# A change to a kernel

A Trainium2 kernel in raw Bass. Each change is traced through the code before it is run; then its result is given, and at the end why.

## The inputs

The reference program's inputs, by name, type and shape:

~~~text
x: float32 [6250, 256]
src: int32 [100000]
dst: int32 [100000]
L0_gnn_W1: float32 [6, 256, 256]
L0_gnn_b1: float32 [6, 256]
L0_gnn_g1: float32 [6, 256]
L0_gnn_be1: float32 [6, 256]
L0_gnn_W2: float32 [6, 256, 256]
L0_gnn_b2: float32 [6, 256]
L0_gnn_g2: float32 [6, 256]
L0_gnn_be2: float32 [6, 256]
L0_mix_kln_weight: float32 [8, 1, 32]
L0_mix_kln_bias: float32 [8, 1, 32]
L0_mix_vln_weight: float32 [8, 1, 32]
L0_mix_vln_bias: float32 [8, 1, 32]
L0_ffn_Wr: float32 [256, 8]
L0_ffn_br: float32 [8]
L0_ffn_W1: float32 [8, 256, 256]
L0_ffn_b1: float32 [8, 256]
L0_ffn_g1: float32 [8, 256]
L0_ffn_be1: float32 [8, 256]
L0_ffn_m1: float32 [8, 256]
L0_ffn_v1: float32 [8, 256]
L0_ffn_W2: float32 [8, 256, 256]
L0_ffn_b2: float32 [8, 256]
L0_ffn_g2: float32 [8, 256]
L0_ffn_be2: float32 [8, 256]
L0_ffn_m2: float32 [8, 256]
L0_ffn_v2: float32 [8, 256]
L0_ffn_Wo: float32 [8, 256, 256]
L0_ffn_bo: float32 [8, 256]
~~~

## The kernel

This version passes the check below. Parts that the changes do not touch are left out, as marked.

~~~python
from contextlib import ExitStack
import concourse.bass as bass
from concourse import mybir
ACT = mybir.ActivationFunctionType
ALU = mybir.AluOpType
AX = mybir.AxisListType
I16 = mybir.dt.int16
U16 = mybir.dt.uint16
BF16 = mybir.dt.bfloat16
FP8 = mybir.dt.float8e4
F32 = mybir.dt.float32
F32R = mybir.dt.float32r
I32 = mybir.dt.int32
N = 6250
C = 256
E = 100000
LAYERS = 6
HEADS = 8
EXPERTS = 8
NB = 49
# ... lines 21 to 25 left out
GN = CH * NG
GW = 125
GJ = 17
NGW = GN // GW
NGU = NGW * GJ
# ... lines 31 to 37 left out
WIN = 5
NWT = -((GN - N) // (128 * WIN))
NR = (NGU + 127) // 128
NWA = NWT + NR
# ... lines 42 to 48 left out
FC = 512
# ... lines 50 to 53 left out
class Lane:
# ... lines 55 to 59 left out
    def wait(self, *tokens):
        for t in tokens:
# ... lines 62 to 64 left out
            if self.waited.get(sem.name, 0) < value:
# ... lines 66 to 76 left out
    def dma(self, slot, out, in_, *tokens):
        self.wait(*tokens)
        sem = slot.sem
        slot.n += 16
        self.code.append(lambda e: e.dma_start(out, in_).then_inc(sem, 16))
        return (sem, slot.n)
# ... lines 83 to 105 left out
def tt(q, out, a, b, op, *w):
    return q.do(lambda e: e.tensor_tensor(out, a, b, op=op), *w)
# ... lines 108 to 117 left out
def copy(q, out, a, *w):
    return q.do(lambda e: e.tensor_copy(out, a), *w)
def act(q, out, a, func, bias, scale, *w):
    return q.do(lambda e: e.activation(out, a, func, bias=bias, scale=scale), *w)
def acopy(q, out, a, *w):
    return q.do(lambda e: e.activation(out, a, ACT.Copy), *w)
# ... lines 124 to 127 left out
def memset(q, out, v, *w):
    return q.do(lambda e: e.memset(out, v), *w)
def mm(q, out, lhsT, rhs, start, stop, *w):
    q.quiet(lambda e: e.matmul(out, lhsT, rhs, start=start, stop=stop, skip_group_check=True), *w)
def mmd(q, out, lhsT, rhs, start, stop, *w):
    return q.do(lambda e: e.matmul(out, lhsT, rhs, start=start, stop=stop, skip_group_check=True), *w)
def tr(q, out, a, ident, *w):
    return q.do(lambda e: e.transpose(out, a, ident), *w)
def bcast(ap, axis, shape):
    return ap.unsqueeze(axis).to_broadcast(shape)
# ... lines 138 to 143 left out
def gnn_program(nc, x, src, dst, gW1, gb1, gg1, gbe1, gW2, gb2, gg2, gbe2,
                klw, klb, vlw, vlb, fWr, fbr, fW1, fb1, fg1, fbe1, fm1, fv1,
                fW2, fb2, fg2, fbe2, fm2, fv2, fWo, fbo, out):
    ctx = ExitStack()
    def sb(name, shape, dt, scope=ctx):
        return scope.enter_context(nc.sbuf_tensor(name, shape, dt))
# ... lines 150 to 163 left out
    PS = ctx.enter_context(nc.psum_tensor("PS", [128, 8, 512], F32))
    V, A, T, G, S = (Lane(sem(n)) for n in ("v_m", "a_m", "t_m", "g_m", "s_m"))
    slots = {}
    def slot(name):
        if name not in slots:
            slots[name] = Slot(sem("d_" + name))
        return slots[name]
# ... lines 171 to 174 left out
    ident = sb("ident", [128, 128], F32)
# ... lines 176 to 181 left out
    gdst = sb("gdst", [128, NGU], F32, mid)
    gsrc = sb("gsrc", [128, NGU], I32, mid)
    iog = sb("iog", [128, GW], F32, mid)
    after = ExitStack()
    GH = [None, None, sb("GH2", [128, 2, C], F32R, after)]
    SG = [sb(f"SG{i}", [128, GW], F32R, after) for i in range(NS_H)]
    after.close()
    scal = sb("scal", [128, 2, NWT * 128], BF16, mid)
# ... lines 190 to 193 left out
    SG0 = [sb("SG00", [128, GW], F32R, first)]
    used = 4 * (2 * 2 * C + 2 * C + GW)
# ... lines 196 to 198 left out
    SG0 += [sb(f"SG0{i}", [128, GW], F32R, first) for i in (1, 2)]
# ... lines 200 to 213 left out
    ti = sb("ti", [128, NWT, 128], I32, xs)
    blk = sb("blk", [128, NWT, 128], I32, xs)
# ... lines 216 to 246 left out
    ok = sb("ok", [128, NWT, 128], F32, edg)
    code = sb("code", [128, NWT, 128], F32, edg)
    slo = sb("slo", [128, NWT, 128], F32, edg)
    key = sb("key", [128, NWT, 128], U16, edg)
    eq = [sb(f"eq{i}", [128, NWT, 128], BF16, edg) for i in range(3)]
    b23 = sb("b23", [128, 2 * NWT + NR], F32, edg)
# ... lines 253 to 265 left out
    zw = sb("zw", [GW, C], F32, win)
# ... lines 267 to 275 left out
    z3L = sb("z3L", [128, 2, 500], F32R, t3)
# ... lines 277 to 344 left out
    t_thi = G.do(lambda e: e.iota(thi[:, 0:NWT, :], [[128 * WIN, NWT], [WIN, 128]], base=GN, channel_multiplier=0))
    t_thg = G.do(lambda e: e.iota(thi[:, NWT:NWA, :], [[128, NR], [1, 128]], base=0, channel_multiplier=0))
    t_w5i = G.do(lambda e: e.iota(w5i[:, 0:NWT], [[128 * WIN, NWT]], base=GN, channel_multiplier=WIN))
# ... lines 348 to 357 left out
    t_th = copy(V, thr[:, 0:NWT, :], thi[:, 0:NWT, :], t_thi)
    t = window_of(thi[:, NWT:NWA, :], t_thg)
    t_th = tsc(V, thr[:, NWT:NWA, :], thi[:, NWT:NWA, :], float(GW), None, ALU.mult, None, t)
    t_mcf = copy(V, mcf[:, :], mcol[:, :], t_mcol)
    rows = pkd[0:128 * ROWS].rearrange("(r q) -> r q", q=128)
    t_less = [None, None]
    def count_rows(k):
        t = tsc(V, less[k % 2][:, :, :], thr[:, :, :], mcf[:, k:k + 1], None, ALU.is_gt, None, t_mcf, t_th, t_less[k % 2])
        for c in range(NWA):
            t_less[k % 2] = mmd(T, PS[:, 0, c:c + 1], less[k % 2][:, c, :], oneb[:, :], k == 0 and c == 0,
# ... lines 368 to 378 left out
    t_r1 = copy(V, rowi[:, 0, :], PS[:, 0, 0:NWA], t_cnt1)
    t_ones = memset(V, ones[:, :], 1.0)
    t_pad = memset(V, hhi[96:128, NB - 1, :].bitcast(F32), 0.0)
    t_id = tsc(V, ident[:, :], diff[:, :], 0.0, None, ALU.is_equal, None, t_diff)
    t_idb = copy(V, idb[:, :], ident[:, :], t_id)
    t = window_of(rw[:, 1, :], copy(V, rw[:, 1, :], rw[:, 0, :], t_rw))
    t_w5 = tsc(V, w5i[:, NWT:NWA], rw[:, 1, :], float(GW), None, ALU.mult, None, t, t_w5i)
# ... lines 386 to 388 left out
    t_iog = copy(V, iog[:, :], ii[:, 0:GW], t_ii)
# ... lines 390 to 392 left out
    def fetch_x(g):
        u, b0 = g % 3, GB * g
        use = x_tok.get(("use", g - 3))
# ... lines 396 to 402 left out
    def norm_a(g, V=V, G=G):
# ... lines 404 to 408 left out
        b = slice(b0, b0 + GB)
        t = tsc(V, va[:, b], mv[:, b, 1], 1e-5, None, ALU.add, None, t)
        x_tok["rs", g] = tt(G, rs[:, b], va[:, b], half[:, 0:GB], ALU.pow, t, t_half)
    def norm_b(g, V=V, A=A, S=S, scale=None):
        u, b0 = g % 3, GB * g
        b = slice(b0, b0 + GB)
# ... lines 415 to 430 left out
    def norm_c(g, A=A):
        b0 = GB * g
        if g < NB // GB - 1:
            return acopy(A, hhi[:, b0:b0 + GB, :], XN[:, b0:b0 + GB, :], x_tok["xn", g])
        acopy(A, hhi[:, b0:b0 + GB - 1, :], XN[:, b0:b0 + GB - 1, :], x_tok["xn", g])
        return acopy(A, hhi[0:LASTB, NB - 1, :], XN[0:LASTB, NB - 1, :], t_pad)
# ... lines 437 to 458 left out
    t = tt(V, dd[:, :, :], e1[:, :, :], bcast(w5i[:, :], 2, [128, NWA, 128]), ALU.is_lt, t, t_w5)
    t = red(V, cnt2[:, :], dd[:, :, :], ALU.add, t)
    t = stt(V, off[:, :], PS[:, 0, 0:NWA], 128.0, cnt2[:, :], ALU.mult, ALU.add, t)
    t = copy(V, rowi[:, 1, :], off[:, :], t)
    t = tsc(V, rowi[:, 1, :], rowi[:, 1, :], 3, None, ALU.logical_shift_right, None, t)
    t_r2 = tt(V, rowi[:, 1, NWT:NWA], rowi[:, 1, NWT:NWA], rw[:, 2, :], ALU.add, t, t_rw)
# ... lines 465 to 471 left out
    DD, E2 = dd[:, 0:NWT, :], e2[:, 0:NWT, :]
    t = tsc(V, e1[:, :, :], e2[:, :, :], 8191, None, ALU.bitwise_and, None, t_e2)
    t_dda = tt(V, dd[:, :, :], e1[:, :, :], bcast(w5i[:, :], 2, [128, NWA, 128]), ALU.subtract, t)
# ... lines 475 to 482 left out
    t_gs = copy(V, gs[:, :, :], e2[:, NWT:NWA, :], t_e2s)
    ev = [None, None]
    j = 0
    for what, tw, to, n_ in ((slo, t_slo, scal[:, 0, :], 128 * NWT), (code, t_code, scal[:, 1, :], 128 * NWT),
                             (gs, t_gs, gsrc, NGU), (dd[:, NWT:NWA, :], t_dda, gdst, NGU)):
        for a in range(0, n_, 256):
            b = min(a + 256, n_)
            for k in range(a, b, 128):
                r = min(128, b - k)
                t = tr(T, PS[:, 2 + j % 2, k - a:k - a + r], what[0:r, k // 128, :], ident[0:r, 0:r], tw, t_id, ev[j % 2])
            ev[j % 2] = acopy(A, to[:, a:b], PS[:, 2 + j % 2, 0:b - a], t)
            j += 1
    for m in range(2):
        t = tr(T, PS[:, 1, 120 * m:120 * (m + 1)], prm[:, 128 * m:128 * (m + 1)], ident[0:120, 0:120], t_prm, t_id)
    t_pT = acopy(A, pT[:, :, :].rearrange("p a b -> p (a b)"), PS[:, 1, 0:240], t)
    t_b2 = tsc(V, b23[:, 0:NWT], dd[:, 0:NWT, 127], float(WIN), None, ALU.is_lt, None, t_dda)
    t = tsc(V, lastr[:, 1, :], dd[:, NWT:NWA, 127], float(GW), None, ALU.is_lt, None, t_dda)
    t_b1 = tt(V, b23[:, 2 * NWT:2 * NWT + NR], lastr[:, 0, :], lastr[:, 1, :], ALU.mult, t, t_last)
    t = tsc(V, ok[:, :, :], DD, -1.0, 6.0, ALU.max, ALU.min, t_code)
    t_key = stt(V, key[:, :, :], e2[:, 0:NWT, :], 8.0, ok[:, :, :], ALU.mult, ALU.add, t, t_e2s)
    t_eq = [None] * 3
    for j in range(1, 11):
        i = j % 3
        t = tt(V, eq[i][:, :, 0:128 - j], key[:, :, j:128], key[:, :, 0:128 - j], ALU.is_equal, t_key, t_eq[i])
        for bank, a, b in ((4, 0, 4), (5, 4, NWT)):
            t_eq[i] = mmd(T, PS[:, bank, 0:128 * (b - a)].rearrange("p (w q) -> p w q", q=128)[:, :, 0:128 - j], idb[:, :],
                          eq[i][:, a:b, 0:128 - j], j == 1, j == 10, t, t_idb)
    for bank, a, b in ((4, 0, 4), (5, 4, NWT)):
        t = red(V, b23[:, NWT + a:NWT + b], PS[:, bank, 0:128 * (b - a)].rearrange("p (w q) -> p w q", q=128)[:, :, 0:127],
                ALU.add, t_eq[10 % 3])
    t = tsc(V, b23[:, NWT:2 * NWT], b23[:, NWT:2 * NWT], 4.0, None, ALU.is_ge, None, t)
    t = red(V, bad[:, 2:3], b23[:, :], ALU.add, t, t_b2, t_b1, t_bad)
    t = red(V, bad[:, 3:4], bad[:, 0:3], ALU.add, t)
    t = mmd(T, PS[0:1, 0, 16:17], bad[:, 3:4], ones[:, 0:1], True, True, t, t_r2, t_ones)
# ... lines 517 to 525 left out
    def mixer(V, A, T, G, S, mem, bank, tag, *ready):
        xq, xc, sq, th, hm, bm, vwb, KV = (mem[k] for k in ("xq", "xc", "sq", "th", "hm", "bm", "vwb", "KV"))
        t1c, t1r, kbr = mem["t1c"], mem["t1r"], mem["kbr"]
        use = {}
# ... lines 530 to 533 left out
        def sums_fetch(b):
            u, r = b % 2, rows_of(b)
            tok["x", b] = S.dma(slot(f"xq{tag}{u}"), xq[u][0:r, :], xnd[128 * b:128 * b + r, :], use.get(("x", u)), *ready)
        def sums_a(b):
            u, r = b % 2, rows_of(b)
            xh = xq[u][0:r, :].rearrange("p (h d) -> p h d", d=32)
            full = [r, HEADS, 32]
            m_, v_, s_, q_ = (hm[0:r, i, :] for i in range(4))
            t = red(V, m_, xh, ALU.add, tok["x", b], V.last())
            t = tsc(V, m_, m_, 1.0 / 32.0, None, ALU.mult, None, t)
            t = use["x", u] = tt(V, xc[0:r, :, :], xh, bcast(m_, 2, full), ALU.subtract, t)
            tok["sq"] = act(A, sq[0:r, :, :], xc[0:r, :, :], ACT.Square, 0.0, 1.0, t, tok.get("v"))
        def sums_v(b):
# ... lines 547 to 550 left out
            t2 = tsc(V, s_, half[0:r, 0:HEADS], -1.0, None, ALU.mult, None, t)
            tok["root"] = tt(G, s_, v_, s_, ALU.pow, t2)
# ... lines 553 to 561 left out
        def sums_t(b):
            u, r = b % 2, rows_of(b)
            t, q_ = tok["q"], hm[0:r, 3, :]
            tok["t", b] = tt(V, th[u][0:r, :, 0:128].rearrange("p m (h d) -> p m h d", d=32),
                             xc[0:r, :, :].rearrange("p (m h) d -> p m h d", h=4),
                             bcast(q_.rearrange("p (m h) -> p m h", h=4), 3, [r, 2, 4, 32]), ALU.mult, t, use.get(("t", u)))
        def sums_b(b, start_, stop_):
            u, r = b % 2, rows_of(b)
            for m in range(2):
                use["t", u] = mmd(T, PS[:, bank, 129 * m:129 * m + 129], th[u][0:r, m, 0:128], th[u][0:r, m, 0:129],
                                  start_ and m == 0, stop_ and m == 1, tok["t", b], tok["ones"])
            tok["sum"] = use["t", u]
        def keep(first_):
            for m in range(2):
                for to, at_ in ((KV[:, m, :], PS[:, bank, 129 * m:129 * m + 128]),
                                (t1c[:, m:m + 1], PS[:, bank, 129 * m + 128:129 * m + 129])):
                    if first_:
                        t = copy(V, to, at_, tok["sum"])
                    else:
                        t = tt(V, to, at_, to, ALU.add, tok["sum"], tok["T2"])
            tok["T2"] = t
        def products_fetch():
# ... lines 584 to 588 left out
            for i, p in enumerate((vlw, vlb)):
                S.dma(slot("mix" + tag), vwb[:, i, :, :].rearrange("p a b -> p (a b)"),
                      bcast(p.rearrange("h o d -> (h o d)"), 0, [128, C]), *w)
            tok["par"] = S.dma(slot("mix" + tag), kbr.rearrange("p a b -> p (a b)"), klb.rearrange("h o d -> o (h d)"))
        def products():
            vw, vb = vwb[:, 0, :, :], vwb[:, 1, :, :]
            for m in range(2):
                t_r = tr(T, PS[0:1, bank, 128 * m:128 * (m + 1)], t1c[:, m:m + 1], ident[:, :], tok["T2"])
            t = tt(V, t1r, PS[0:1, bank, 0:256].rearrange("p (m d) -> p m d", m=2), vw[0:1, :, :], ALU.mult, t_r, tok["par"])
            t = stt(V, t1r, vb[0:1, :, :], float(N), t1r, ALU.mult, ALU.add, t)
            for m in range(2):
                t_rk = mmd(T, PS[:, bank, 256 + 128 * m:256 + 128 * (m + 1)], kbr[:, m, :], t1r[:, m, :], True, True, t)
            for m in range(2):
# ... lines 602 to 606 left out
                tok["KV"] = tt(V, k_, k_, ident[:, :], ALU.add, t)
# ... lines 608 to 610 left out
        def out_fetch_x(b):
            u, r = b % 2, rows_of(b)
            tok["x", b] = S.dma(slot(f"xq{tag}{u}"), xq[u][0:r, :], xnd[128 * b:128 * b + r, :], use.get(("o", u)), tok["KV"])
# ... lines 614 to 618 left out
        def out_a(b):
            u, r = b % 2, rows_of(b)
            for m in range(2):
                t = tr(T, PS[:, bank, 128 * m:128 * m + r], xq[u][0:r, 128 * m:128 * (m + 1)], ident[0:r, 0:r],
                       tok["x", b], use["bank"])
            use["o", u] = t
            tok["xnT", b] = use["bank"] = acopy(A, xnT[u][:, :, 0:r],
                                                PS[:, bank, 0:256].rearrange("p (m n) -> p m n", m=2)[:, :, 0:r], t,
                                                use.get(("mm", u)))
        def out_b(b):
            u, r = b % 2, rows_of(b)
            for m in range(2):
                t = mmd(T, PS[0:r, bank, 128 * m:128 * (m + 1)], xnT[u][:, m, 0:r], KV[:, m, :], True, True, tok["xnT", b],
                        use["bank"])
            use["mm", u] = t
# ... lines 634 to 638 left out
    def expert_weights(V, A, S, st_, hi, lo, tag, *ready):
        use = [None, None]
        def piece(e_, j):
            w = (fW1, fW2, fWo)[j]
            t = S.dma(slot("fst" + tag), st_[:, :, :], w[e_].rearrange("(k p) m -> p k m", p=128), use[0], *ready)
            def split():
                t1 = acopy(A, hi[:, :, :], st_[:, :, :], t, use[1], *ready)
                t2 = use[0] = tt(V, lo[:, :, :], st_[:, :, :], hi[:, :, :].bitcast(F32), ALU.subtract, t1, use[1])
                S.dma(slot("fsw" + tag), whd[e_, j], hi[:, :, :].bitcast(F32), t1)
                use[1] = S.dma(slot("fsw" + tag), wld[e_, j], lo[:, :, :].bitcast(F32), t2)
            return split
        return piece
    def short_windows():
        V, A, T, G, S = (Lane(sem(n)) for n in ("v_w", "a_w", "t_w", "g_w", "s_w"))
# ... lines 653 to 663 left out
        def high_weights():
            w_tok[0] = acopy(A, Wh[:, :, :], wst[:, :, :], w_dma[0], w_use[0])
        def low_weights():
            t = w_tok[0]
            w_tok[0] = tt(V, Wl[:, :, :], wst[:, :, :], Wh[:, :, :].bitcast(F32), ALU.subtract, t, w_use[0])
# ... lines 669 to 671 left out
        def first_h(q, *w):
            e_ = min(2 * q + 2, NB)
            r = 128 if e_ < NB else LASTB
            t = tt(G, hlo[0:r, 2 * q:e_, :], XN[0:r, 2 * q:e_, :], hhi[0:r, 2 * q:e_, :].bitcast(F32), ALU.subtract, t_pd, *w)
# ... lines 676 to 682 left out
        def one_hots(i, g):
            u = (13 * i + g) % 2
            w0, np_ = 50 * i + 4 * g, min(2, 25 - 2 * g)
            for x_, (dst_, width) in enumerate(((LB[u], 128), (RB[u], CODES))):
                full = [128, np_, width, 2]
                what = scal[:, x_, w0:w0 + 2 * np_].rearrange("p (g x) -> p g x", x=2)
                lr_tok[u] = tt(V, dst_[:, 0:np_, :, :], bcast(iot2[:, 0:width, :], 1, full), bcast(what, 2, full),
                               ALU.is_equal, lr_free[u])
        def build_pair(i, j):
            u = (13 * i + j // 2) % 2
            bank = 6 + (25 * i + j) % 2 if i else (6, 7, 0, 1, 2, 3)[j % 6]
            for x_ in range(2):
                t_m = mmd(T, PS[:, bank, CODES * x_:CODES * (x_ + 1)], LB[u][:, j % 2, :, x_], RB[u][:, j % 2, :, x_],
# ... lines 696 to 704 left out
        def build_end(i):
            d = d0 = GN + HC * i
            while d < d0 + HC:
                e_ = min(d0 + HC, (d // 128 + 1) * 128)
                seg = A8[i % 2][:, d // 128, d - d0:e_ - d0]
                t = add8(V, seg, seg, ident[:, d % 128:d % 128 + e_ - d], pair_tok[i])
# ... lines 711 to 716 left out
        def cast(view, nb, n, eng, *tw):
            u = ring_n[0] % RING
            ring_n[0] += 1
            dst_ = U[:, u, 0:nb * n]
            if len(view.shape) == 4:
                dst_ = dst_.rearrange("p (b h d) -> p b h d", b=nb, d=HC)
            else:
                dst_ = dst_.rearrange("p (b d) -> p b d", b=nb)
            return u, (acopy if eng is A else copy)(eng, dst_, view, *tw, ring_free[u])
        def products(u, t, blocks, n, bank, first, last):
            for k, b in enumerate(blocks):
                rhs = U[:, u, k * n:(k + 1) * n]
                for m in range(2):
                    for i, h in enumerate((hhi, hlo)):
                        o = PS[:, bank + m, 0:n]
                        end_ = k == len(blocks) - 1 and i == 1
                        tok = (mmd if end_ and m == 1 else mm)(
# ... lines 734 to 737 left out
        def split3(to, m, xa, xb, n, halves, *w):
            for k in range(2):
                for j, (l_, r_) in enumerate(((Wh, xa), (Wl, xa), (Wh, xb))):
                    t = (mmd if k == 1 and j == 2 else mm)(
                        T, to, l_[:, k, 128 * m:128 * (m + 1)], r_[:, k, 0:n], k == 0 and j == 0,
                        k == 1 and j == 2, *w, halves[k])
            return t
        zs_free = [None]
        mlp_free = [None, None]
        def mlp1_a(ch):
# ... lines 748 to 750 left out
            if ch["bank"] is None:
                view = ZT[:, :, ch["d0"]:ch["d0"] + n]
                t = acopy(A, zsH[:, :, 0:n], view, ch["agg"], zs_free[0])
                ch["zs"] = tt(V, lo[:, :, 0:n], view, zsH[:, :, 0:n].bitcast(F32), ALU.subtract, t)
                return
            bank = ch["bank"]
            for m in range(2):
                t = acopy(A, zsH[:, m, 0:n], PS[:, bank + m, 0:n], ch["agg"], zs_free[0])
                t = tt(V, lo[:, m, 0:n], PS[:, bank + m, 0:n], zsH[:, m, 0:n].bitcast(F32), ALU.subtract, t)
# ... lines 760 to 762 left out
        def mlp1_b(ch):
            n = ch["n"]
            xa, xb = ch["x"]
            ch["z1"] = [split3(mlp1_out(ch, m), m, xa, xb, n, [ch["zs"]] * 2, w_tok[0], *(mlp_free if ch["l"] == 0 else mlp_free[m:m + 1]))
# ... lines 767 to 777 left out
        gat = dict(tok={}, mm=[None] * NS_H, bank=None, zt=None, self_=None, zw=None, turn=[None, None])
        def gather_layer(l, table, *ready):
# ... lines 780 to 782 left out
            gat["mm"] = [None] * NS_H
# ... lines 784 to 786 left out
            def fetch(u):
                if u < NGU:
                    g = u % ns
                    row_tok[u] = G.gather(slot(f"gat{g}"), gs_[g], table, gsrc[:, u:u + 1], N, split_tok.get(u - ns), *ready)
            def split(u):
                if u < NGU:
                    g, s_ = u % ns, u % NS_H
                    hi, lo = hs[s_][:, 0, :], hs[s_][:, 1, :]
                    tsc(V, oh[s_][:, :], iog[:, :], gdst[:, u:u + 1], None, ALU.is_equal, None, gat["mm"][s_], *ready)
                    t = acopy(A, hi, gs_[g], row_tok[u], gat["mm"][s_], *ready)
                    split_tok[u] = tt(V, lo, gs_[g], hi.bitcast(F32), ALU.subtract, t, gat["mm"][s_])
            def own_rows(w):
                if w < NGW:
                    gat["self_"] = S.dma(slot("zw"), zw[:, :], table[GW * w:GW * (w + 1), :], gat["zw"], *ready)
# ... lines 801 to 808 left out
            def product(u):
                w, j = divmod(u, GJ)
                s_ = u % NS_H
                gat["mm"][s_] = t = mmd(T, PS[0:GW, bank, 0:2 * C], oh[s_][:, :], hs[s_][:, :, :].rearrange("p a c -> p (a c)"),
# ... lines 813 to 815 left out
                if j == GJ - 1:
                    t = tt(V, zw[:, :], PS[0:GW, bank, 0:C], zw[:, :], ALU.add, t, gat["self_"])
                    gat["sum"] = tt(V, zw[:, :], PS[0:GW, bank, C:2 * C], zw[:, :], ALU.add, t)
            def turn_w(w):
                for m in range(2):
                    t = tr(T, PS[:, bank, GW * m:GW * (m + 1)], zw[:, 128 * m:128 * (m + 1)], ident[0:GW, 0:GW], gat["sum"])
                gat["zw"] = t
                own_rows(w + 1)
                gat["bank"] = acopy(A, ZT[:, :, GW * w:GW * (w + 1)],
                                    PS[:, bank, 0:2 * GW].rearrange("p (m n) -> p m n", m=2), t, *ready)
                per = 2 if l == 0 else 4
                if w % per == per - 1:
                    i = w // per
                    groups.append(dict(d0=GW * per * i, n=GW * per, i=(NHC if l == 0 else NDC) + i, l=l, bank=None, agg=gat["bank"],
# ... lines 830 to 835 left out
        def keep_busy(n, *w):
            for _ in range(n):
                mm(T, PS[:, 0, 0:128], ident[:, :], ident[:, :], True, True, *w)
# ... lines 839 to 914 left out
        for l in range(LAYERS):
# ... lines 916 to 921 left out
            def turn(q):
# ... lines 923 to 925 left out
                nb = e_ - 2 * q
                for k in range(nb):
                    for m in range(2):
                        a = 128 * (2 * q + k)
                        t = tr(T, PS[0:r, bank, 256 * k + 128 * m:256 * k + 128 * (m + 1)], ZT[:, m, a:a + r], ident[:, :],
                               relu_tok[q if q < 2 else q // 2 + 1], bank_free[bank])
                view = PS[0:r, bank, 0:256 * nb].rearrange("p (b c) -> p b c", b=nb)
                t = acopy(A, hhi[0:r, 2 * q:e_, :], view, t)
                t = tt(V, hlo[0:r, 2 * q:e_, :], view, hhi[0:r, 2 * q:e_, :].bitcast(F32), ALU.subtract, t)
# ... lines 935 to 937 left out
                rows = Gr[0:r, 2 * (q % 2):2 * (q % 2) + nb, :]
                t = tt(G, rows, hhi[0:r, 2 * q:e_, :].bitcast(F32), hlo[0:r, 2 * q:e_, :].bitcast(F32), ALU.add, t,
                       gat["turn"][q % 2], *strm_ready)
                to = hd[256 * q:256 * q + r * nb, :]
                gat["turn"][q % 2] = S.dma(slot(f"hw{q % 2}"), to.rearrange("(b p) c -> p b c", b=nb), rows, t)
# ... lines 943 to 982 left out
            for i, ch in enumerate(chunks):
# ... lines 984 to 986 left out
                units += [dict(ch=ch, k=k, blocks=b, first=k == 0, last=k == len(mine) - 1) for k, b in enumerate(mine)]
            def cast_unit(w):
                ch, k, blocks = w["ch"], w["k"], w["blocks"]
                i, n, b0, nb = ch["i"], ch["n"], blocks[0], len(blocks)
                if l == 0:
                    on_act = k % 2 == 1
                    w["u"], w["t"] = cast(A8[i % 2][:, b0:b0 + nb, :], nb, n, A if on_act else V, a8_tok[i])
# ... lines 994 to 999 left out
                s_, o = tile["slot"], b0 % NTB
                view = At[s_][:, 0:nh, o:o + nb, :].rearrange("p h b d -> p b h d") if nh > 1 else At[s_][:, 0, o:o + nb, :]
                w["u"], w["t"] = cast(view, nb, n, V if i == 0 or k % (3 if l < 3 else 2) == 0 else A, tile["t"])
# ... lines 1003 to 1007 left out
                    s_, b0, ch = tile["slot"], tile["b0"], tile["ch"]
# ... lines 1009 to 1031 left out
            for idx in range(len(units) + LEAD):
# ... lines 1033 to 1038 left out
                ch["agg"] = products(w["u"], w["t"], w["blocks"], ch["n"], ch["bank"], w["first"], w["last"])
# ... lines 1040 to 1056 left out
                while g_steps and (g_all - len(g_steps)) * (g_to - g_from) < g_all * (n - g_from + 1):
# ... lines 1058 to 1060 left out
                    g_done = [gat["bank"], *[t for t in gat["mm"] if t], V.last()] if not g_steps else None
# ... lines 1062 to 1116 left out
            def second_prep(c):
# ... lines 1118 to 1121 left out
                if c == 0:
                    two[c] = []
                    for m in range(2):
                        t_h = copy(V, xa[:, m, 0:n], ZT[:, m, d0:d0 + n], t[m], *buf_free[c])
                        two[c].append(tt(V, xb[:, m, 0:n], ZT[:, m, d0:d0 + n], xa[:, m, 0:n].bitcast(F32), ALU.subtract, t_h,
# ... lines 1127 to 1129 left out
                t = copy(V, xa[:, :, 0:n], ZT[:, :, d0:d0 + n], t, *buf_free[c % 3])
                two[c] = [tt(q, xb[:, m, 0:n], ZT[:, m, d0:d0 + n], xa[:, m, 0:n].bitcast(F32), ALU.subtract, t,
# ... lines 1132 to 1136 left out
            for c in range(n2):
# ... lines 1138 to 1142 left out
                tm = [split3(PS[:, banks[p] + m, 0:n], m, xa, xb, n, two[c], w_tok[0], *bk_free[p]) for m in range(2)]
# ... lines 1144 to 1170 left out
    def any_graph():
        V, A, T, G, S = (Lane(sem(n)) for n in ("v_s", "a_s", "t_s", "g_s", "s_s"))
        for q in (V, A, T, G, S):
            q.wait(*pro_end)
        qs = {k: sem("q_" + k) for k in ("pool", "pe", "tr", "S", "mm", "z", "go", "rows", "old", "gat0", "zat0", "sct0", "gat1", "zat1", "sct1")}
# ... lines 1176 to 1202 left out
        t2 = G.do(lambda e: e.iota(tri[:, :], [[0, 1]], base=N, channel_multiplier=1))
        t_lm = tsc(V, lm[:, :], lmi[:, :], 0.0, None, ALU.is_lt, None, t)
        t_trf = copy(V, trf[:, :], tri[:, :], t2)
# ... lines 1206 to 1209 left out
        def emit_edges(l, t_hd):
# ... lines 1211 to 1233 left out
            def pe(e):
                with e.Fori(0, NEC):
                    e.wait_ge(qs["pe"], 1)
                    e.sem_clear(qs["pe"])
                    e.transpose(PS[0:EC, 0, 0:EC], cf[:, 0:1].to_broadcast([EC, EC]), ident[0:EC, 0:EC]).then_inc(qs["tr"], 1)
                    e.wait_ge(qs["S"], 1)
                    e.sem_clear(qs["S"])
                    e.wait_ge(qs["rows"], 1)
                    e.sem_clear(qs["rows"])
                    e.matmul(PS[0:EC, 1, 0:C], SM[:, :], Gt[:, :], start=True, stop=True).then_inc(qs["mm"], 1)
            def dve(e):
# ... lines 1245 to 1248 left out
                with e.Fori(0, NEC) as i:
# ... lines 1250 to 1254 left out
                    e.wait_ge(qs["tr"], 1)
                    e.sem_clear(qs["tr"])
                    step(e.tensor_scalar(SM[:, :], PS[0:EC, 0, 0:EC], cf[:, 0:1], None, op0=ALU.is_equal), 4)
                    e.sem_inc(qs["S"], 1)
                    step(e.tensor_tensor(SL[:, :], SM[:, :], lm[:, :], op=ALU.mult), 5)
                    step(e.tensor_reduce(dup[:, :], SL[:, :], axis=AX.X, op=ALU.max), 6)
                    step(e.tensor_tensor(wf[:, :], trf[:, :], cf[:, :], op=ALU.subtract), 7)
                    step(e.scalar_tensor_tensor(wi[:, :], wf[:, :], dup[:, 0:1], cf[:, :], op0=ALU.mult, op1=ALU.add), 8)
                    e.wait_ge(qs["mm"], 1)
                    e.sem_clear(qs["mm"])
# ... lines 1265 to 1268 left out
                    e.wait_ge(qs["go"], 1)
                    e.sem_clear(qs["go"])
                    e.sem_clear(chain)
            self_sem = qs_chain
            G.quiet(pool)
            T.quiet(pe)
            V.quiet(dve)
            return memset(V, dup[:, :], 0.0)
        qs_chain = sem("q_chain")
        def mlp(Wt, bias, src_of, store):
            for c in range(NCH):
                n = min(CH, N - CH * c)
                rhs, tw = src_of(c, n)
                for m in range(2):
                    for k in range(2):
                        t = mmd(T, PS[:, 4 + m, 0:n], Wt[:, k, 128 * m:128 * (m + 1)], rhs[:, k, 0:n], k == 0, k == 1,
                                tw, A.last())
                for m in range(2):
                    t_e = act(A, ZT[:, m, CH * c:CH * c + n], PS[:, 4 + m, 0:n], ACT.Identity, pT[:, m, bias:bias + 1], 1.0, t)
                    V.do(lambda e, m=m, c=c, n=n: e.bn_stats(stS[:, m, c, :], ZT[:, m, CH * c:CH * c + n]), t_e, V.last())
                store(c, n, t_e)
        def bn(gi, bi):
            for m in range(2):
                t = V.do(lambda e, m=m: e.bn_aggr(mvS[:, m, :], stS[:, m, :, :].rearrange("p a b -> p (a b)")), V.last())
            t = tsc(V, veS[:, :], mvS[:, :, 1], 1e-5, None, ALU.add, None, t)
            t = rsqrt(V, G, bnS[:, :], veS[:, :], half[:, 0:2], t2S[:, :], t, A.last())
            t = tt(V, bnS[:, :], bnS[:, :], pT[:, :, gi], ALU.mult, t)
            t = tt(V, t2S[:, :], mvS[:, :, 0], bnS[:, :], ALU.mult, t)
            return tt(V, bnB[:, :], pT[:, :, bi], t2S[:, :], ALU.subtract, t)
        for l in range(LAYERS):
            for i, w in enumerate((gW1, gW2)):
                t_W = S.dma(slot("W_s"), W[i][:, :, :], w[l].rearrange("(k p) m -> p k m", p=128), T.last())
            t_z = emit_edges(l, t_hd)
            def from_zd(c, n):
                for m0 in range(0, n, 128):
                    r = min(128, n - m0)
                    t = S.dma(slot("zb"), zb[0:r, :], zd[CH * c + m0:CH * c + m0 + r, :], t_z, T.last())
                    for m in range(2):
                        t_t = tr(T, PS[:, 2, 128 * m:128 * m + r], zb[0:r, 128 * m:128 * (m + 1)], ident[0:r, 0:r], t, A.last())
                    acopy(A, zt[:, :, m0:m0 + r], PS[:, 2, 0:256].rearrange("p (m n) -> p m n", m=2)[:, :, 0:r], t_t)
                return zt, A.last()
            T.wait(t_W)
            mlp(W[0], GP["b1"] + l, from_zd, lambda c, n, t: None)
            t_bn = bn(GP["g1"] + l, GP["be1"] + l)
            def from_z1(c, n):
                for m in range(2):
                    t = act(A, ZT[:, m, CH * c:CH * c + n], ZT[:, m, CH * c:CH * c + n], ACT.Relu,
                            bnB[:, m:m + 1], bnS[:, m:m + 1], t_bn, A.last(), V.last())
                return ZT[:, :, CH * c:CH * c + n], t
            def keep(c, n, t):
                if l == LAYERS - 1:
                    S.dma(slot("z2d"), z2d[:, :, CH * c:CH * c + n].rearrange("m p n -> p m n"),
                          ZT[:, :, CH * c:CH * c + n], t)
            mlp(W[1], GP["b2"] + l, from_z1, keep)
            t_bn = bn(GP["g2"] + l, GP["be2"] + l)
            if l < LAYERS - 1:
                for b in range(NB):
                    r = rows_of(b)
                    for m in range(2):
                        t = act(A, zt[:, m, 0:r], ZT[:, m, 128 * b:128 * b + r], ACT.Relu, bnB[:, m:m + 1], bnS[:, m:m + 1],
                                t_bn, T.last())
                    for m in range(2):
                        t2 = tr(T, PS[0:r, 3, 128 * m:128 * (m + 1)], zt[:, m, 0:r], ident[:, :], t)
                    t2 = acopy(A, zb[0:r, :], PS[0:r, 3, 0:C], t2, (slots["hd"].sem, slots["hd"].n), (slots["zb"].sem, slots["zb"].n))
                    t_hd = S.dma(slot("hd"), hd[128 * b:128 * b + r, :], zb[0:r, :], t2)
        for f in affine(V, G, V.last(), A.last(), T.last()):
            f()
        fetch_small(S, V.last(), A.last(), T.last(), *landed("fsws", "z2d", "zd", "hd", "zb", "W_s", "pds0", "pds1"))
        load(S, ck[0])
        load(S, ck[1])
        fetch_experts(S, range(EXPERTS))
        end = [V.last(), A.last(), T.last(), G.last()] + [(s.sem, s.n) for k, s in slots.items() if k in ("z2d", "hd", "zd", "zb", "W_s", "fsws", "pds0", "pds1")]
        for q in (V, A, T, G, S):
            q.wait(*end)
        return V, A, T, G, S
    mid.close()
    ffn = ExitStack()
    acc = [sb(f"acc{i}", [128, 4, C], F32, ffn) for i in range(2)]
    xl = sb("xl", [128, 4, C], F32, ffn)
    xh = [sb(f"xh{i}", [128, 2, FC], F32R, ffn) for i in range(2)]
# ... lines 1349 to 1373 stand in the diff
    aB = sb("aB", [128, 2, 2, EXPERTS], F32, ffn)
    at = sb("at", [128, 2, EXPERTS], F32, ffn)
    ffn.close()
    ck = []
    for c in range(NFC):
        n0 = max(0, FC * c - FC // 2)
        n = min(N, FC * c + FC // 2) - n0
        ck.append(dict(c=c, u=c % 2, n0=n0, n=n, blocks=[(k, 128 * k, min(128, n - 128 * k)) for k in range((n + 127) // 128)]))
    def affine(V, G, *ready):
        pieces = []
        for s, (b, g_, be, m_, v_) in enumerate((("b1", "g1", "be1", "m1", "v1"), ("b2", "g2", "be2", "m2", "v2"))):
            P = {k: pT[:, :, FP[k]:FP[k] + EXPERTS] for k in (b, g_, be, m_, v_)}
            aS_, aB_ = aS[:, s, :, :], aB[:, s, :, :]
            tok = []
            def power(P=P, v_=v_, aS_=aS_, aB_=aB_, tok=tok):
                t = tsc(V, aB_, P[v_], 1e-3, None, ALU.add, None, *ready)
                tok.append(tt(G, aS_, aB_, half[:, 0:16].rearrange("p (a b) -> p a b", a=2), ALU.pow, t))
            def rest(P=P, b=b, g_=g_, be=be, m_=m_, aS_=aS_, aB_=aB_, tok=tok):
                t = newton(V, aS_, aB_, at[:, :, :], tok[0], V.last())
                t = tt(V, aS_, aS_, P[g_], ALU.mult, t)
                t = tt(V, at[:, :, :], P[b], P[m_], ALU.subtract, t)
                t = tt(V, at[:, :, :], at[:, :, :], aS_, ALU.mult, t)
                tt(V, aB_, at[:, :, :], P[be], ALU.add, t)
            pieces += [power, rest]
        return pieces
    SHARED = ["wr", "br", "zc0", "zc1", "ptc0", "ptc1"] + [f"we{e_}" for e_ in range(EXPERTS)]
    use = {}
    def restart():
        for k in SHARED:
            slot(k).n = 0
    def rows4(d):
        whole = d["n"] // 128 * 128
        return [p for p in ((0, whole), (whole, d["n"])) if p[0] < p[1]]
    def rows_at(ap, d, a, b):
        v = ap[d["n0"] + a:d["n0"] + b, :]
        return v.rearrange("(k p) c -> p k c", p=128) if b - a >= 128 else v.unsqueeze(1)
    def blocks_of(tile, a, b):
        return tile[0:min(128, b - a), a // 128:(b + 127) // 128, :]
    def load(S, d, *ready):
        u, n0, n, nb = d["u"], d["n0"], d["n"], len(d["blocks"])
        d["z"] = S.dma(slot(f"zc{u}"), zc[u][:, :, 0:n], z2d[:, :, n0:n0 + n].rearrange("m p n -> p m n"), use.get(("zc", u)), *ready)
        for a, b in rows4(d):
            d["p"] = S.dma(slot(f"ptc{u}"), blocks_of(ptc[u], a, b), rows_at(pd, d, a, b), use.get(("ptc", u)))
# ... lines 1417 to 1423 stand in the diff
                S.dma(slot(f"we{e_}"), d_[:, e_, :, :, :].bitcast(F32), w[e_].rearrange("j p k c -> p j k c"), *ready)
    fast = short_windows()
    restart()
    slow = any_graph()
# ... lines 1428 to 1440 stand in the diff
                t = (mmd if k == 1 and i == 2 else mm)(
                    T, bank, l_[:, k, 128 * m:128 * (m + 1)] if m is not None else l_[:, k, :], r_[:, k, 0:n],
                    k == 0 and i == 0, k == 1 and i == 2, *w)
        return t
    def prep0(d):
        u, n = d["u"], d["n"]
        for m in range(2):
            d["bn"] = act(A, zc[u][:, m, 0:n], zc[u][:, m, 0:n], ACT.Identity, bnB[:, m:m + 1], bnS[:, m:m + 1], d["z"])
    def prep1(d, half_):
        u = d["u"]
        for k, o, r in d["blocks"][2 * half_:2 * half_ + 2]:
            bk = 6 + k % 2
            for m in range(2):
                t = tr(T, PS[0:r, bk, 128 * m:128 * (m + 1)], zc[u][:, m, o:o + r], ident[:, :], d["bn"], t_df, use.get(bk))
            use["zc", u] = t
            t = tt(V, acc[u][0:r, k, :], PS[0:r, bk, 0:C], ptc[u][0:r, k, :], ALU.add, t, d["p"], *landed(f"out{u}"))
            use[bk] = use["ptc", u] = t
            t = V.do(lambda e, k=k, r=r: e.bn_stats(stF[0:r, k, :], acc[u][0:r, k, :]), t)
            d["mv"] = V.do(lambda e, k=k, r=r: e.bn_aggr(mvF[0:r, k, :], stF[0:r, k, :]), t)
    def prep2(d):
        u = d["u"]
        t = tsc(V, veF[:, :], mvF[:, :, 1], 1e-5, None, ALU.add, None, d["mv"])
        t = rsqrt(V, G, rsF[:, :], veF[:, :], half[:, 0:4], tmF[:, :], t)
        for k, o, r in d["blocks"]:
            d["xl"] = tsc(V, xl[0:r, k, :], acc[u][0:r, k, :], mvF[0:r, k, 0:1], rsF[0:r, k:k + 1], ALU.subtract, ALU.mult, t,
                          use.get("xl"))
    def prep3(d):
        u, n = d["u"], d["n"]
        for m in range(2):
            for k, o, r in d["blocks"]:
                t = tr(T, PS[:, 6 + m, o:o + r], xl[0:r, k, 128 * m:128 * (m + 1)], ident[0:r, 0:r], d["xl"], use.get(6 + m))
            use["xl"] = t
# ... lines 1473 to 1489 stand in the diff
        t = red(V, mx_, w_, ALU.add, t)
# ... lines 1491 to 1506 stand in the diff
    preps = [prep0, lambda d: prep1(d, 0), lambda d: prep1(d, 1), prep2, prep3, prep4, prep5, prep6, prep7]
    def layer_mm(g, s):
        d, e_ = ck[g // EXPERTS], g % EXPERTS
        n, u, v = d["n"], d["u"], g % 2
        xa, xb = (xh[u], xo[u]) if s == 0 else (hh[0][v], hl[0][v])
        t_in = d["x"] if s == 0 else d["h0", e_]
        ts_ = [split3(PS[:, 2 * s + m, 0:n], wh[:, e_, s, :, :], wl[:, e_, s, :, :], xa, xb, m, n, t_in, t_w[e_],
                      use.get(2 * s + m)) for m in range(2)]
        if s == 0:
            use["x", u] = ts_[1]
        else:
            use["h0", v] = ts_[1]
        return ts_
    def layer_act(g, s, ts_):
        d, e_ = ck[g // EXPERTS], g % EXPERTS
        n, v = d["n"], g % 2
        for m in range(2):
            t = use[2 * s + m] = act(A, rt[s][:, m, 0:n], PS[:, 2 * s + m, 0:n], ACT.Relu, aB[:, s, m, e_:e_ + 1],
                                     aS[:, s, m, e_:e_ + 1], ts_[m], use.get(("rt", s)))
        t = (acopy if s else copy)((V, A)[s], hh[s][v][:, :, 0:n], rt[s][:, :, 0:n], t, use.get((f"h{s}", v)))
        d[f"h{s}", e_] = use["rt", s] = tt(V, hl[s][v][:, :, 0:n], rt[s][:, :, 0:n], hh[s][v][:, :, 0:n].bitcast(F32),
                                           ALU.subtract, t)
    def last_mm(g):
        d, e_ = ck[g // EXPERTS], g % EXPERTS
        u, v = d["u"], g % 2
        for k, o, r in d["blocks"]:
            bk, h_ = 4 + k // 2, 256 * (k % 2)
            for q in range(2):
                for i, (l_, r_) in enumerate(((hh[1][v], wh), (hh[1][v], wl), (hl[1][v], wh))):
                    t = (mmd if q == 1 and i == 2 else mm)(
                        T, PS[0:r, bk, h_:h_ + C], l_[:, q, o:o + r], r_[:, e_, 2, q, :], q == 0 and i == 0,
                        q == 1 and i == 2, d["h1", e_], t_w[e_], use.get(bk))
            d["y", k] = d["y", k - k % 2] = t
        use["h1", v] = t
    def last_add(g):
        d, e_ = ck[g // EXPERTS], g % EXPERTS
        u = d["u"]
        for k, o, r in d["blocks"]:
            bk, h_ = 4 + k // 2, 256 * (k % 2)
            d["acc", k] = use[bk] = use["sw", u] = stt(V, acc[u][0:r, k, :], PS[0:r, bk, h_:h_ + C], sw[u][0:r, k, e_:e_ + 1],
                                                       acc[u][0:r, k, :], ALU.mult, ALU.add, d["y", k], d["sw"], d["acc", k])
        if e_ == EXPERTS - 1:
            for a, b in rows4(d):
                S.dma(slot(f"out{u}"), rows_at(out, d, a, b), blocks_of(acc[u], a, b), *[d["acc", k] for k, o, r in d["blocks"]])
    for f in preps[0:5]:
        f(ck[0])
    router()
    for g in range(STEPS + 2):
        c, e_ = divmod(g, EXPERTS)
        if g < STEPS:
            t0 = layer_mm(g, 0)
            layer_act(g, 0, t0)
        if g < 2:
            for f in preps[5 + 2 * g:7 + 2 * g]:
                f(ck[0])
        if c + 1 < NFC and e_ != 1:
            preps[max(e_ - 1, 0)](ck[c + 1])
        if 0 < c < NFC and e_ < 2:
            preps[EXPERTS - 1 + e_](ck[c])
        if c + 2 < NFC and e_ == 4:
            load(S, ck[c + 2])
        if 1 <= g <= STEPS:
            t1 = layer_mm(g - 1, 1)
            layer_act(g - 1, 1, t1)
        if g >= 2:
            last_mm(g - 2)
            last_add(g - 2)
    S.wait(*landed("out0", "out1"))
    experts = [V, A, T, G, S]
    with nc.Block() as block:
        def engine(i):
            def program(e):
                common[i].run(e)
                e.wait_ge(*t_flag)
                short = e.value_load(flag[0:1, 0:1], min_val=0, max_val=1)
                with e.If(short == 1):
                    fast[i].run(e)
                with e.Else():
                    slow[i].run(e)
                experts[i].run(e)
# ... lines 1587 to 1615 left out
~~~

## The check

Each version is built for the chip and then run in the instruction-level simulator with its race detector on. The run must end, and the outputs must be finite and agree with the reference within bounds. A version can fail by a data race, a semaphore race, a deadlock, NaN or inf, wrong values, a read of memory that it has not written, or a refusal by the build. The simulator fills memory that was never written with NaN and refuses most reads of bytes that still belong to an earlier tile.

## Change 1, to the kernel above

~~~diff
--- before.py
+++ after.py
@@ -1349,25 +1349,25 @@
     xo = [sb(f"xo{i}", [128, 2, FC], F32R, ffn) for i in range(2)]
     rt = [sb(f"rt{i}", [128, 2, FC], F32, ffn) for i in range(2)]
     sw = [sb(f"sw{i}", [128, 4, EXPERTS], F32, ffn) for i in range(2)]
-    lg = sb("lg", [EXPERTS, FC], F32, ffn)
-    sb("gap", [128, (2 * NGU + GW + 128 * NWT + 2 * NB * 128) - (13 * FC + 12 * C + 8 * EXPERTS) + 8], F32, ffn)
+    swp = sb("swp", [128, 4, 72], F32R, ffn)
+    swT = sb("swT", [72, 4, 128], F32R, ffn)
+    bo3 = sb("bo3", [72, C], F32R, ffn)
+    sb("gap", [128, (2 * NGU + GW + 128 * NWT + 2 * NB * 128) - (13 * FC + 13 * C + 8 * EXPERTS + 288) + 8], F32, ffn)
     wh = sb("wh", [128, EXPERTS, 3, 2, C], F32R, ffn)
     wl = sb("wl", [128, EXPERTS, 3, 2, C], F32R, ffn)
     wrs = sb("wrs", [128, 2, EXPERTS], F32, ffn)
-    wrh = sb("wrh", [128, 2, EXPERTS], F32R, ffn)
-    wrl = sb("wrl", [128, 2, EXPERTS], F32R, ffn)
+    wr2 = sb("wr2", [128, 2, 2 * EXPERTS], F32R, ffn)
     br_b = sb("br_b", [128, EXPERTS], F32, ffn)
-    bo = sb("bo", [EXPERTS, C], F32, ffn)
+    bo = sb("bo", [72, C], F32, ffn)
     stF = sb("stF", [128, 4, 6], F32, ffn)
     mvF = sb("mvF", [128, 4, 2], F32, ffn)
     rsF = sb("rsF", [128, 4], F32, ffn)
     veF = sb("veF", [128, 4], F32, ffn)
     tmF = sb("tmF", [128, 4], F32, ffn)
-    swT = sb("swT", [EXPERTS, 4, 128], F32, ffn)
     mx = sb("mx", [128, 4], F32, ffn)
     hh = [[sb(f"hh{s}{i}", [128, 2, FC], F32R, ffn) for i in range(2)] for s in range(2)]
     hl = [[sb(f"hl{s}{i}", [128, 2, FC], F32R, ffn) for i in range(2)] for s in range(2)]
-    sb("gap2", [128, 400], F32, ffn)
+    sb("gap2", [128, 912], F32, ffn)
     zc = [sb(f"zc{i}", [128, 2, FC], F32, ffn) for i in range(2)]
     ptc = [sb(f"ptc{i}", [128, 4, C], F32, ffn) for i in range(2)]
     aS = sb("aS", [128, 2, 2, EXPERTS], F32, ffn)
@@ -1417,7 +1417,8 @@
     def fetch_small(S, *ready):
         S.dma(slot("wr"), wrs[:, :, :], fWr.rearrange("(k p) m -> p k m", p=128), *ready)
         S.dma(slot("br"), br_b[:, :], bcast(fbr, 0, [128, EXPERTS]))
-        S.dma(slot("br"), bo[:, :], fbo)
+        for i in range(3):
+            S.dma(slot("br"), bo[32 * i:32 * i + EXPERTS, :], fbo)
     def fetch_experts(S, which, *ready):
         for e_ in which:
             for d_, w in ((wh, whd), (wl, wld)):
@@ -1428,13 +1429,18 @@
     V, A, T, G, S = (Lane(sem(n)) for n in ("v_f", "a_f", "t_f", "g_f", "s_f"))
     t_w = [landed(f"we{e_}")[0] for e_ in range(EXPERTS)]
     t_wrs, t_br = landed("wr", "br")
-    t_bo = t_br
     aff = {}
     def router():
-        t = acopy(A, wrh[:, :, :], wrs[:, :, :], t_wrs)
-        aff["wr"] = tt(V, wrl[:, :, :], wrs[:, :, :], wrh[:, :, :].bitcast(F32), ALU.subtract, t)
+        t = acopy(A, wr2[:, :, 0:EXPERTS], wrs[:, :, :], t_wrs)
+        aff["wr"] = tt(V, wr2[:, :, EXPERTS:2 * EXPERTS], wrs[:, :, :], wr2[:, :, 0:EXPERTS].bitcast(F32), ALU.subtract, t)
+        t0 = memset(V, bo3[:, :].bitcast(F32), 0.0)
+        aff["swp"] = memset(V, swp[:, :, :].bitcast(F32), 0.0)
+        for i in range(3):
+            t = copy(V, bo3[32 * i:32 * i + EXPERTS, :], bo[32 * i:32 * i + EXPERTS, :], t_br, t0)
+        low = slice(64, 64 + EXPERTS)
+        aff["bo"] = tt(V, bo3[low, :], bo[low, :], bo3[low, :].bitcast(F32), ALU.subtract, t)
     t_df = memset(V, mvF[:, :, :], 0.0)
-    t_df = memset(V, PS[:, 7, 0:4 * EXPERTS], 0.0)
+    t_df = memset(V, PS[:, 6, 0:8 * EXPERTS], 0.0)
     def split3(bank, wa, wb, xa, xb, m, n, *w):
         for k in range(2):
             for i, (l_, r_) in enumerate(((wa, xa), (wb, xa), (wa, xb))):
@@ -1473,17 +1479,20 @@
             t = acopy(A, xh[u][:, m, 0:n], PS[:, 6 + m, 0:n], t, use.get(("x", u)))
             d["x"] = use[6 + m] = tt(V, xo[u][:, m, 0:n], PS[:, 6 + m, 0:n], xh[u][:, m, 0:n].bitcast(F32), ALU.subtract, t)
     def prep4(d):
-        u, n = d["u"], d["n"]
-        t = split3(PS[0:EXPERTS, 6, 0:n], wrh, wrl, xh[u], xo[u], None, n, d["x"], aff["wr"], use.get(6))
-        d["lg"] = use[6] = copy(V, lg[:, 0:n], PS[0:EXPERTS, 6, 0:n], t, use.get("lg"))
+        u = d["u"]
+        for k, o, r in d["blocks"]:
+            at_ = 16 * k
+            for q in range(2):
+                mm(T, PS[0:r, 6, at_:at_ + 16], xh[u][:, q, o:o + r], wr2[:, q, :], q == 0, False, d["x"], aff["wr"], use.get(6))
+                t = (mmd if q else mm)(T, PS[0:r, 6, at_:at_ + 8], xo[u][:, q, o:o + r], wr2[:, q, 0:EXPERTS], False, q == 1)
+        d["lg"] = t
     def prep5(d):
         u, nb = d["u"], len(d["blocks"])
         w_, mx_ = sw[u][:, 0:nb, :], mx[:, 0:nb]
         full = [128, nb, EXPERTS]
-        for k, o, r in d["blocks"]:
-            t = use["lg"] = tr(T, PS[0:r, 7, 8 * k:8 * k + 8], lg[:, o:o + r], ident[0:8, 0:8], d["lg"], use.get(7))
-        t = use[7] = tt(V, w_, PS[:, 7, 0:8 * nb].rearrange("p (k e) -> p k e", e=EXPERTS), bcast(br_b[:, :], 1, full), ALU.add,
-                        t, t_br, use.get(("sw", u)))
+        parts = PS[:, 6, 0:16 * nb].rearrange("p (k j e) -> p k j e", j=2, e=EXPERTS)
+        t = tt(V, w_, parts[:, :, 0, :], bcast(br_b[:, :], 1, full), ALU.add, d["lg"], t_br, use.get(("sw", u)))
+        t = use[6] = tt(V, w_, parts[:, :, 1, :], w_, ALU.add, t)
         t = red(V, mx_, w_, ALU.max, t)
         t = tt(V, w_, w_, bcast(mx_, 2, full), ALU.subtract, t)
         t = act(A, w_, w_, ACT.Exp, 0.0, 1.0, t)
@@ -1491,16 +1500,21 @@
         t = V.do(lambda e: e.reciprocal(mx_, mx_), t)
         d["sw"] = tt(V, w_, w_, bcast(mx_, 2, full), ALU.mult, t)
     def prep6(d):
-        u = d["u"]
+        u, nb = d["u"], len(d["blocks"])
+        w_ = sw[u][:, 0:nb, :]
+        t = copy(V, swp[:, 0:nb, 0:EXPERTS], w_, d["sw"], aff["swp"], use.get("swp"))
+        copy(V, swp[:, 0:nb, 64:64 + EXPERTS], w_)
+        t = tt(V, swp[:, 0:nb, 32:32 + EXPERTS], w_, swp[:, 0:nb, 0:EXPERTS].bitcast(F32), ALU.subtract, t)
         for k, o, r in d["blocks"]:
-            t = tr(T, PS[0:EXPERTS, 7, 128 * k:128 * k + r], sw[u][0:r, k, :], ident[0:r, 0:r], d["sw"], use.get(7))
+            t2 = tr(T, PS[0:72, 7, 128 * k:128 * k + r], swp[0:r, k, :].bitcast(F32), ident[0:r, 0:r], t, use.get(7))
+        use["swp"] = t2
         flat = swT[:, :, :].rearrange("e k n -> e (k n)")
-        d["swT"] = use[7] = copy(V, flat[:, 0:d["n"]], PS[0:EXPERTS, 7, 0:d["n"]], t, use.get("swT"))
+        d["swT"] = use[7] = copy(V, flat[:, 0:d["n"]], PS[0:72, 7, 0:d["n"]], t2, use.get("swT"))
     def prep7(d):
         u = d["u"]
         for k, o, r in d["blocks"]:
             bk, h_ = 6 + k // 2, 256 * (k % 2)
-            t = use["swT"] = mmd(T, PS[0:r, bk, h_:h_ + C], swT[:, k, 0:r], bo[:, :], True, True, d["swT"], t_bo, use.get(bk))
+            t = use["swT"] = mmd(T, PS[0:r, bk, h_:h_ + C], swT[:, k, 0:r], bo3[:, :], True, True, d["swT"], aff["bo"], use.get(bk))
         for k, o, r in d["blocks"]:
             bk, h_ = 6 + k // 2, 256 * (k % 2)
             d["acc", k] = use[bk] = tt(V, acc[u][0:r, k, :], PS[0:r, bk, h_:h_ + C], acc[u][0:r, k, :], ALU.add, t)
~~~

### Trace

1. Hunks in diff order.
- Layout: `lg` goes; `swp` [128,4,72], `swT` [72,4,128] and `bo3` [72,C] arrive before `gap`. `wrh`/`wrl` merge into `wr2`, `bo` grows to 72 partitions, the old `swT` goes, and `gap2` becomes 912.
- `fetch_small`: three DMAs of `fbo` at partitions 0, 32, 64 on slot `br`.
- `router`: fills `wr2`, `bo3`, zeroes `swp`. `t_df` now clears bank 6, columns 0:64.
- `prep4`: matmuls into bank 6, 16 columns per block. `prep5`: reads bank 6.
- `prep6`: builds `swp`, transposes to bank 7, copies to `swT`. `prep7`: K=72 product with `bo3`.

2. Layout, in 4-byte words per partition. Before `gap`: acc and xl are 12C, xh, xo and rt are 12FC, sw is 64, swp is 288, swT is 512 = FC, bo3 is 256 = C. The total 13FC + 13C + 64 + 288 = 10336 is exactly what the new expression subtracts, so `wh` keeps its address. The gap is positive, since 2·NB·128 = 12544 alone exceeds 10336. After `wl`, `wr2` has 32 words as `wrh` and `wrl` had; `bo` stays 256. Removing `swT` takes 512, and 400 + 512 = 912 restores it, so zc and ptc stay put. Only mx and hh/hl move down by 2 KiB.

3. Does anything still use the bytes of the new `swp` and `bo3` when `router` clears them without a wait? `router()` follows `preps[0:5]` of ck[0]. The V queue has by then waited on transposes in `prep1`, which waited on A's `prep0`, and on G's power in `prep2`. T, A and G work of the earlier branch precedes those in their queues. The slow branch also waits on `end`, DMA slots included. The fast branch's tail is omitted; the printed chain covers its engines but not every DMA there. hh's moved bytes are first written later still, after T's tokens.

4. `bo` DMAs: slot `br` now counts 4 × 16 = 64 per branch. `restart()` zeroes `br` before the slow branch, and `t_br` takes the total through `landed`. `fetch_small` is the common function, so both branches give the same total when each calls it once; the fast call is in omitted lines. A full count over all four DMAs is what the Trainium skill's DMA page requires. Sources and destinations are 8 × C rows.

5. `router` values. `t0` zeroes all 72 rows; three copies wait `t_br, t0` and fill rows 0:8, 32:40, 64:72 with rounded values. The subtraction waits the third copy and replaces rows 64:72 by the low part, elementwise in place. Its two SBUF inputs both start at partition 64, hence one quadrant. T later waits `aff["bo"]`, whose V count includes every earlier copy; V is strict FIFO. The F32 bitcast memset of an F32R tensor writes zero, already exact in F32R.

6. `wr2`: A writes columns 0:8, V writes 8:16 after A's token, T waits `aff["wr"]`. Prep4 is `preps[5]`, first called at g=0 after `router()`, so the key exists.

7. Accumulation in bank 6, block k=0: q=0 starts on columns 0:16, then xo adds to 0:8; q=1 adds 16 and 8 columns. Columns 0:8 hold xh·wh + xo·wh, and 8:16 hold xh·wl. Block k=1 starts at 16:32. The Trainium skill's PSUM page says a start clears the whole bank's bits; does that harm block 0? Its group is complete by then and data is kept. Blocks 2 and 3 do likewise, at 32 and 48. Columns 8:16 never see a stop flag; the same page says that flag has no effect, and the helper passes `skip_group_check=True`.

8. `prep4` no longer sets `use[6]`. Can bank 6 be rewritten before `prep5` reads it? At g=0 the two run together. For later chunks prep4 is at e_=6 and prep5 at e_=7; between them the only matmuls are those of `layer_mm` (banks 0 to 3) and `last_mm` (4, 5). Prep5 waits `d["lg"]`, the last block's matmul, and stores its second read as `use[6]`; prep7 waits on that before writing bank 6. The preceding writer is held too: prep4 waits `use.get(6)` and `d["x"]`.

9. Partial blocks. Chunk 0 has n=256, two full blocks. Chunk 12 has n0=5888, n=362, blocks 128, 128, 106. Prep5 reads columns 32:48 on partitions 106 to 127, not written by prep4. Prep3 wrote columns 0:362 on all 128 partitions of bank 6, and `t_df` cleared columns 0:64 at the outset. Values are finite and the max is subtracted before Exp; those rows never enter a transpose of 0:106.

10. `t_df` itself moves from bank 7 to bank 6 with no explicit wait. Slow branch: `end` drains everything. Fast branch: the last reader of bank 6 is in omitted lines, so the order cannot be quoted; bank 7 stood under the same queue position. Prep1's transposes wait `t_df` for both banks.

11. `prep6`: first copy waits `d["sw"]`, the swp clearing and the previous transposes. The second copy has no waits of its own but is queued behind them and touches 64:72. The subtraction writes 32:40 after the first copy. T waits the subtraction's token, which counts the second copy too. Transposes are [r,72] to [72,r] at columns 128k in bank 7, 512 fp32 at most, one bank. `use[7]` from prep3 is waited. The copy to `swT[:, 0:n]` reads exactly the written n columns and waits prep7's previous readers.

12. `prep7`: rows 0:8 give high·high, 32:40 give low·high, 64:72 give high·low; the remaining rows are zero on both sides. K=72 matches, and both operands are F32R. Chunk 12's third block uses bank 7 after prep6's copy, waited through `use.get(7)`. `acc` adds follow as before.

13. Legality: partition starts 0, 32, 64; each V instruction has at most one PSUM input; moving widths are 16, 8 and 256. The Trainium skill does not say that F32R bars K=72 or 8 columns.

14. Forecast: the riskiest new access is the bank 6 memset at the head of the expert part, closed by `q.wait(*end)` in the slow branch but only partly visible in the fast one. The bank 6 reuse between prep4 and prep5 is closed by `d["lg"]` and `use[6]`. No printed line leads to a failure, so a pass is expected.

Verdict before the run: it passes the check (chance of passing: 82 in 100).

### Result

The version passed the check.

## Why change 1 passed

A near version failed with a data race:

~~~text
RaceCondition: Single-core race (core 0)
WRITE(zc0) without proper synchronization with prior op READ(z3L) which is PE instruction #17961, but this WRITE is only synchronized with PE instructions through #17925. The current op is SDMA packets on HWDGE queue of SP (qSPDynamicHW) engines 0,1,2,3,4,5,6,7,8,9,10,11,12,13,14,15 (#1423 on engine 0).
Prior Instruction I-56860 :  PE Matmult out=[dt.float32@PS_set+3584:[[4096, 128], [1, 500]]] in=[dt.float32r@z3L_set+500:[[1000, 128], [1, 500]], dt.float32r@Wh_set+384:[[512, 128], [1, 128]]] start_tensor_calc=False stop_tensor_calc=True tile_size=(128, 128) tile_position=(0, 0)  update:S[t_w]++1
[cut]
~~~

From that version to this one:

~~~diff
--- before.py
+++ after.py
@@ -1368,5 +1368,5 @@
     hh = [[sb(f"hh{s}{i}", [128, 2, FC], F32R, ffn) for i in range(2)] for s in range(2)]
     hl = [[sb(f"hl{s}{i}", [128, 2, FC], F32R, ffn) for i in range(2)] for s in range(2)]
-    sb("gap2", [128, 400], F32, ffn)
+    sb("gap2", [128, 912], F32, ffn)
     zc = [sb(f"zc{i}", [128, 2, FC], F32, ffn) for i in range(2)]
     ptc = [sb(f"ptc{i}", [128, 4, C], F32, ffn) for i in range(2)]
@@ -1430,5 +1430,4 @@
     t_w = [landed(f"we{e_}")[0] for e_ in range(EXPERTS)]
     t_wrs, t_br = landed("wr", "br")
-    t_bo = t_br
     aff = {}
     def router():
~~~

The easiest place to break was the address of `zc`. The change takes the old `swT` (4·128 = 512 words per partition) out of the region between `wl` and `zc`. It grows `gap2` from 400 to 912 words, so 512 words go and 512 come, and `zc` keeps its address. The new `gap` expression does the same for `wh`. Its subtraction of 13·FC + 13·C + 64 + 288 = 10336 words equals the tiles now ahead of it, `swp`, `swT` and `bo3` included.

The near version kept `gap2` at 400, which put `zc0` 512 words (2048 bytes) lower. The message reports the result: the SP queue's DMA writes `zc0` over bytes of `z3L` that PE instruction #17961 still reads, while the write is ordered only with PE instructions through #17925. The write is likely `load` for the first chunk, prefetched before the short branch ends; that call is left out. The other differing line, `t_bo = t_br`, has no reader left and is inert.

The deciding rule comes from the message: a DMA write over reused SBUF needs a wait covering the last reader when another engine, here PE, reads the bytes. In the passing version the padding keeps `zc` where the existing waits suffice; no new wait does it.

The trace in hindsight. The forecast was right. Step 2 decided it: "400 + 512 = 912 restores it, so zc and ptc stay put", and its totals recount correctly. It did not say which reader a shifted `zc` would meet.



Step 14 ranks "the bank 6 memset" as the riskiest access, whereas the near version's run puts the sensitive spot at `zc0` over `z3L`. Steps 3, 4 and 10 rest partly on left-out lines: the fast branch's tail, its `fetch_small` call and its last bank 6 reader. For the simulated run the pass settles those doubts, and also step 13's on F32R with K=72 and 8 columns. The chip was not run.

To carry over. When tiles are moved or resized in a region that overlays an earlier phase, add up the words ahead of each prefetched DMA target. If its address shifts, check that the waits on its first write cover the last reader of the bytes it now takes.
